# A change to a kernel

A Trainium2 kernel in raw Bass. Each change is traced through the code before it is run; then its result is given, and at the end why.

## The inputs

From the reference program:

~~~python
kernel_name = 'mk_cond_seq_d4_seqx_r4_98c09a'
~~~

The reference program's inputs, by name, type and shape:

~~~text
x: float32 [2, 1024, 256]
cond_1024: float32 [2, 256]
L0_cond_attention_weights: float32 [256, 16]
L0_cond_temperature: float32 [1, 1, 16]
L0_cond_values: float32 [256, 16, 64]
L0_cond_operator: float32 [1024, 256]
L0_cond_ff1: float32 [512, 256]
L0_cond_ff1_bias: float32 [1, 1, 256]
L0_cond_ff2: float32 [256, 256]
L0_cond_ff2_bias: float32 [1, 1, 256]
L0_cond_ln_gamma: float32 [256]
L0_cond_ln_beta: float32 [256]
L1_cond_norm1_w: float32 [256]
L1_cond_film1_w: float32 [256, 512]
L1_cond_film1_b: float32 [512]
L1_cond_q_w: float32 [256, 256]
L1_cond_q_b: float32 [256]
L1_cond_k_w: float32 [256, 256]
L1_cond_k_b: float32 [256]
L1_cond_v_w: float32 [256, 256]
L1_cond_v_b: float32 [256]
L1_cond_proj_w: float32 [256, 256]
L1_cond_proj_b: float32 [256]
L1_cond_norm2_w: float32 [256]
L1_cond_film2_w: float32 [256, 512]
L1_cond_film2_b: float32 [512]
L1_cond_mlp_w1: float32 [256, 1024]
L1_cond_mlp_b1: float32 [1024]
L1_cond_mlp_w2: float32 [1024, 256]
L1_cond_mlp_b2: float32 [256]
L2_cond_ln_g: float32 [256]
L2_cond_ln_b: float32 [256]
L2_cond_Wg: float32 [256, 256]
L2_cond_bg: float32 [256]
L2_cond_Wb: float32 [256, 256]
L2_cond_bb: float32 [256]
L2_cond_Wqkv: float32 [768, 256]
L2_cond_bqkv: float32 [768]
L2_cond_Wp: float32 [256, 256]
L2_cond_bp: float32 [256]
L2_cond_W1: float32 [1024, 256]
L2_cond_b1: float32 [1024]
L2_cond_W2: float32 [256, 1024]
L2_cond_b2: float32 [256]
L3_cond_W_ada: float32 [256, 256]
L3_cond_b_ada: float32 [256]
L3_cond_ln1_g: float32 [256]
L3_cond_ln1_b: float32 [256]
L3_cond_Wqkv: float32 [3072, 256]
L3_cond_qn_g: float32 [64]
L3_cond_qn_b: float32 [64]
L3_cond_kn_g: float32 [64]
L3_cond_kn_b: float32 [64]
L3_cond_Wout: float32 [256, 1024]
L3_cond_mlp_g: float32 [256]
L3_cond_mlp_b: float32 [256]
L3_cond_Wgate: float32 [8, 256]
L3_cond_fc1s: float32 [8, 1024, 256]
L3_cond_b1s: float32 [8, 1024]
L3_cond_fc2s: float32 [8, 256, 1024]
L3_cond_b2s: float32 [8, 256]
~~~

## The kernel

This version passes the check below. Parts that the changes do not touch are left out, as marked.

~~~python
from contextlib import ExitStack
import concourse.bass as bass
from concourse import mybir
F32 = mybir.dt.float32
BF16 = mybir.dt.bfloat16
F32R = mybir.dt.float32r
U32 = mybir.dt.uint32
ALU = mybir.AluOpType
ACT = mybir.ActivationFunctionType
AX = mybir.AxisListType
P = 128
B, S, D = 2, 1024, 256
T = B * S // P
TB = S // P
KF = D // P
C = 512
NC = B * S // C
TC = C // P
H = 16
PASSES = ((0, 0), (0, 1), (1, 0))
E = 8
CAP = B * S // E
CT = CAP // P
class Semaphores:
    def __init__(self, nc):
        self.nc, self.held = nc, []
# ... lines 27 to 35 left out
class Stage:
    def __init__(self, nc, sems, name):
        self.nc, self.sems, self.name, self.ctx = nc, sems, name, ExitStack()
# ... lines 39 to 43 left out
    def sb(self, name, shape, dt=F32):
        return self.ctx.enter_context(self.nc.sbuf_tensor(f"{self.name}_{name}", shape, dt))
    def ps(self, name, shape=(P, C), dt=F32):
# ... lines 47 to 51 left out
class Film:
    M = 2 * D // P
    def __init__(self, s, g, w, banks):
        self.g, self.w, self.banks, M = g, w, banks, self.M
        self.fw = [s.sb(f"film_w{i}", [P, KF, 2 * D]) for i in range(2)]
        self.fb = [s.sb(f"film_b{i}", [P, M]) for i in range(2)]
        self.nw = [s.sb(f"film_n{i}", [P, KF]) for i in range(2)]
        self.raw = s.sb("film_raw", [P, 2, M, B])
        self.loaded, self.summed, self.read, self.made = (s.sem(f"film_{n}") for n in ("loaded", "summed", "read", "made"))
    def sp_load(self, sp):
        w = self.w
        for kf in range(KF):
# ... lines 64 to 92 left out
class LaterGains:
    HD = 64
    def __init__(self, s, g, w2, w3, film, banks):
        self.g, self.w2, self.w3, self.film, self.banks = g, w2, w3, film, banks
        self.wgT, self.wbT, self.waT = (s.sb(f"later_{n}", [P, KF, D]) for n in ("wgT", "wbT", "waT"))
        self.condB = s.sb("later_condB", [P, KF, B, P])
        self.lg, self.lb, self.bg, self.bb, self.ba, self.l1b, self.l1g = (
            s.sb(f"later_{n}", [P, KF]) for n in ("lg", "lb", "bg", "bb", "ba", "l1b", "l1g"))
        self.rlg, self.rlb, self.rbg, self.rbb = (s.sb(f"later_{n}", [P, D]) for n in ("rlg", "rlb", "rbg", "rbb"))
        self.gm, self.bt = s.sb("later_gm", [P, KF, B]), s.sb("later_bt", [P, KF, B])
        self.rg = s.sb("later_rg", [P, B, D])
        self.sc = s.sb("later_silu", [P, KF, B])
        self.loaded, self.kept, self.spread, self.silus, self.cols, self.rows, self.step_, self.read = (
            s.sem(f"later_{n}") for n in ("loaded", "kept", "spread", "silu", "col_sums", "row_sums", "step", "read"))
        self.steps = 0
# ... lines 108 to 166 left out
            self.step(dve, dve.tensor_scalar(g["shift3"][:, k, :], colb[:, (2 * KF + k) * B:(2 * KF + k + 1) * B],
                                             self.ba[:, k:k + 1], self.l1b[:, k:k + 1], ALU.add, ALU.add))
        dve.tensor_copy(g["gain3"][:, :, :], self.l1g[:, :].unsqueeze(2).broadcast_to([P, KF, B])).then_inc(self.read, 1)
# ... lines 170 to 189 left out
class CentredWeights:
    HD = 64
    NQ = 3 * H * 64
    def __init__(self, s, g, w):
        self.g, self.w = g, w
        self.raw = s.sb("centre_raw", [P, self.NQ])
        self.tree, self.mean = s.sb("centre_tree", [P, 2 * H, self.HD // 2]), s.sb("centre_mean", [P, 2 * H])
        self.sums = 0
        self.loaded, self.kept, self.totals, self.means, self.centred, self.rounded, self.rest = (
            s.sem(f"centre_{n}") for n in ("loaded", "kept", "totals", "means", "centred", "rounded", "rest"))
# ... lines 200 to 211 left out
    def pool_centre(self, pool, k):
# ... lines 213 to 226 left out
        for i in range(3):
            at = slice(i * 2 * C, (i + 1) * 2 * C)
            hi, lo = (self.g[n][:, k * self.NQ + i * 2 * C:k * self.NQ + (i + 1) * 2 * C] for n in ("w3hi", "w3lo"))
# ... lines 230 to 232 left out
def layer0(nc, sems, g, x, w, w1, w2, w3, nt):
    EPS_ATT, EPS_LN = 1e-30, 1e-6
    FT = H * 64 // P
    with Stage(nc, sems, "l0") as s:
        X, xT = g["X"], g["xT"]
        aw = s.sb("aw", [P, KF, H])
        val = [s.sb(f"val_{n}", [P, KF, H * 64], F32R) for n in ("hi", "lo")]
        op = [s.sb(f"op_{n}", [P, FT, D], F32R) for n in ("hi", "lo")]
        ff1 = s.sb("ff1", [P, 2 * KF, D])
        ff1o = [s.sb(f"ff1o_{n}", [P, KF, D], F32R) for n in ("hi", "lo")]
# ... lines 243 to 248 left out
        cp = [s.sb(f"csum_{n}", [P, KF, C], F32R) for n in ("hi", "lo")]
# ... lines 250 to 257 left out
        ap = [s.sb(f"aT_{n}", [P, 3, C], F32R) for n in ("hi", "lo")]
        oT = s.sb("oT", [P, KF, C])
        oTp = [s.sb(f"oT_{n}", [P, KF, C], F32R) for n in ("hi", "lo")]
# ... lines 261 to 281 left out
        ident = g["ident"]
# ... lines 283 to 439 left out
        def _(pe):
# ... lines 441 to 450 left out
            def score(c):
# ... lines 452 to 546 left out
        def _(dve):
# ... lines 548 to 580 left out
            PIECES = 4
# ... lines 582 to 624 left out
            for c in range(NC):
# ... lines 626 to 660 left out
                for t in range(TC):
# ... lines 662 to 664 left out
                    to = X if c == NC - 1 else res
                    dve.tensor_tensor(to[:, tt, :], bank[4 + t // 2][:, (t % 2) * D:(t % 2 + 1) * D], res[:, tt, :],
                                      ALU.add).then_inc(f2d, 1)
class NormTurn:
    def __init__(self, s, X, gain, shift, ident, banks, eps, mean=True, bufs=2, name="norm"):
        self.X, self.gain, self.shift, self.ident, self.banks = X, gain, shift, ident, banks
        self.eps, self.mean, self.bufs = eps, mean, bufs
        self.st, self.mv = s.sb(f"{name}_st", [P, T, 6]), s.sb(f"{name}_mv", [P, T, 2])
        self.rstd, self.sq = s.sb(f"{name}_rstd", [P, T]), s.sb(f"{name}_sq", [P, T])
        self.xn = s.sb(f"{name}_xn", [P, 2 * TC, D])
        self.out = s.sb(f"{name}_out", [P, bufs, KF, C])
        self.chain, self.inverse, self.root = s.sem(f"{name}_chain"), s.sem(f"{name}_inverse"), s.sem(f"{name}_root")
        self.normed, self.turned, self.ready = s.sem(f"{name}_normed"), s.sem(f"{name}_turned"), s.sem(f"{name}_ready")
        self.steps = 0
# ... lines 679 to 721 left out
        for kf in range(KF):
# ... lines 723 to 728 left out
        for kf in range(KF):
# ... lines 730 to 734 left out
class CarriedNorm(NormTurn):
    FIRST, SMALL = slice(0, TC * D), 3840
    def __init__(self, sems, carry, X, eps, mean, name):
        self.X, self.eps, self.mean, self.bufs, self.steps = X, eps, mean, 2, 0
        at = self.SMALL
        self.xnA = carry[:, self.FIRST].rearrange("p (t d) -> p t d", d=D)
        self.st = carry[:, at:at + 6 * T].rearrange("p (t n) -> p t n", n=6)
        self.mv = carry[:, at + 6 * T:at + 8 * T].rearrange("p (t n) -> p t n", n=2)
        self.rstd, self.sq = carry[:, at + 8 * T:at + 9 * T], carry[:, at + 9 * T:at + 10 * T]
        self.chain, self.inverse, self.root, self.normed, self.turned, self.ready = (sems.sem(f"{name}_{n}") for n in (
            "chain", "inverse", "root", "normed", "turned", "ready"))
    def attach(self, s, gain, shift, ident, banks):
        self.gain, self.shift, self.ident, self.banks = gain, shift, ident, banks
# ... lines 748 to 757 left out
def layer1_qkv(nc, sems, g, w, norm):
    with Stage(nc, sems, "l1qkv") as s:
        full, vf = s.sb("qk", [P, 2 * KF, C]), s.sb("v", [P, TC, D])
        X = g["X"]
# ... lines 762 to 767 left out
        nt = norm.attach(s, g["gain"][:, 0], g["shift"][:, 0], g["ident"], bank[0:2])
        chain0, inverse0, root0, gained0, done0 = (s.sem(f"l0_{n}") for n in ("chain", "inverse", "root", "gained", "done"))
        loaded, scaled, qks, qkc, vs, vc, qkh, qkl, vh, vl = (s.sem(n) for n in (
            "loaded", "bias_scaled", "qk_sum", "qk_copied", "v_sum", "v_copied", "qk_hi", "qk_lo", "v_hi", "v_lo"))
# ... lines 772 to 884 left out
def layer1_attention(nc, sems, g, w, nt):
    with Stage(nc, sems, "l1att") as s:
        X, qp, kp, vp, ident = g["X"], g["qp"], g["kp"], g["vp"], g["ident"]
        wp, bp = s.sb("wp", [P, KF, D]), g["l1_bp"]
        prob = s.sb("prob", [P, 2, S])
        pT = [s.sb(f"pT_{n}", [P, 2, TB, C], F32R) for n in ("hi", "lo")]
        oT = g["l1_oT"]
        nmax, total, inv = (s.sb(n, [P, T]) for n in ("nmax", "total", "inv"))
        score = [s.ps(f"score{i}", (P, S)) for i in range(2)]
        ring = [s.ps(f"ring{i}") for i in range(2)]
        ob = [s.ps(f"out{i}") for i in range(KF)]
        (loaded, xbs, scores, maxes, exps, filled, his, emptied, outs, outc, inverse) = (s.sem(n) for n in (
            "loaded", "bias_added", "scores", "maxes", "exps", "ring_filled", "turned_hi", "ring_emptied", "out_sum",
            "out_copied", "inverse"))
# ... lines 899 to 1006 left out
        def _(act):
            def high(t):
                for half in range(2):
# ... lines 1010 to 1013 left out
                    act.activation(place(0, t, half), ring[use % 2][:, :].rearrange("p (k q) -> p k q", k=TC),
                                   ACT.Copy).then_inc(his, 1)
            for t in range(T + 1):
# ... lines 1017 to 1027 left out
                if t >= 1 and t % TC == 0:
# ... lines 1029 to 1031 left out
                    for m in range(KF):
                        act.wait_ge(outs, gr * KF + m + 1)
                        act.activation(oT[:, m, :], ob[m][:, :], ACT.Copy).then_inc(outc, 1)
def layer1_mlp(nc, sems, g, w, w2nd, norm, nxt):
    F = 4 * D // P
    with Stage(nc, sems, "l1mlp") as s:
        X = g["X"]
# ... lines 1039 to 1042 left out
        yp = [s.sb(f"y_{n}", [P, 2, F, C], F32R) for n in ("hi", "lo")]
        w1p = [s.sb(f"w1_{n}", [P, KF, 4 * D], F32R) for n in ("hi", "lo")]
        w2p = [s.sb(f"w2_{n}", [P, F, D], F32R) for n in ("hi", "lo")]
        xp = [s.sb(f"x_{n}", [P, 2, KF, C], F32R) for n in ("hi", "lo")]
        bank = [s.ps(f"bank{i}") for i in range(8)]
        nt = norm.attach(s, g["gain"][:, 1], g["shift"][:, 1], g["ident"], bank[0:2])
# ... lines 1049 to 1052 left out
        wloaded, loaded = [s.sem(f"w{i + 1}_loaded") for i in range(2)], s.sem("biases_loaded")
# ... lines 1054 to 1059 left out
        def _(sp):
# ... lines 1061 to 1065 left out
            for to, src in ((g["w2qkvT"], w2nd["WqkvT"]), (g["w2pT"], w2nd["WpT"])):
                sp.dma_start(to.rearrange("p (k n) -> p k n", k=KF), src.rearrange("(k p) n -> p k n", p=P)).then_inc(kept, 16)
# ... lines 1068 to 1071 left out
        def _(pool):
            pool.wait_ge(xhs, KF)
            for q, (src, hi, lo) in enumerate(quarters):
# ... lines 1075 to 1077 left out
                pool.tensor_tensor(lo, src, hi.bitcast(F32), ALU.subtract).then_inc(wls, 1)
            pool.wait_ge(loaded, 32)
            for c in range(NC):
# ... lines 1081 to 1084 left out
                for j in range(F):
                    n = c * F + j
                    pool.wait_ge(yhs, n + 1)
                    pool.tensor_tensor(yp[1][:, c % 2, j, :], y[:, n % 4, :], yp[0][:, c % 2, j, :].bitcast(F32),
                                       ALU.subtract).then_inc(yls, 1)
        @block.scalar
        def _(act):
            def high(quads):
                for q in quads:
                    src, hi, lo = quarters[q]
                    if q >= 2:
                        act.wait_ge(wloaded[q // 4], 16)
                    act.activation(hi, src, ACT.Copy).then_inc(whs, 1)
# ... lines 1098 to 1119 left out
        def _(pe):
            nt.pe_turn(pe, 0)
            def down(c):
# ... lines 1123 to 1154 left out
        def _(dve):
            def split(c):
# ... lines 1157 to 1161 left out
                for kf in range(KF):
                    dve.wait_ge(xhs, c * KF + kf + 1)
                    dve.tensor_tensor(xp[1][:, c % 2, kf, :], nt.out[:, c % 2, kf, :], xp[0][:, c % 2, kf, :].bitcast(F32),
                                      ALU.subtract).then_inc(xls, 1)
# ... lines 1166 to 1172 left out
            for q in range(2):
                src, hi, lo = quarters[q]
                dve.wait_ge(whs, q + 1)
                dve.tensor_tensor(lo, src, hi.bitcast(F32), ALU.subtract).then_inc(first_lo, 1)
            nt.dve_stats(dve, 3)
            split(0)
            for c in range(NC):
                for j in range(F):
# ... lines 1181 to 1188 left out
                    if j == 2 and c + 1 < NC:
                        split(c + 1)
# ... lines 1191 to 1193 left out
                    residual(c - 1)
            dve.wait_ge(downc, (NC - 1) * TC)
            nxt.dve_stats(dve, 2)
            dve.wait_ge(nt.turned, 3 * KF)
# ... lines 1198 to 1220 stand in the diff
        self.ob = [s.ps(f"out{i}") for i in range(2)]
        self.loaded = [s.sem(f"loaded{i}") for i in range(2)]
        self.vloaded = [s.sem(f"v_loaded{i}") for i in range(2)]
        self.stored = [s.sem(f"stored{i}") for i in range(2)]
        (self.scores, self.maxes, self.exps, self.invs, self.scaled, self.turned, self.emptied_d, self.emptied_a,
         self.outs, self.ocopied) = (s.sem(n) for n in (
             "scores", "maxes", "exps", "inverses", "scaled", "turned", "emptied_by_dve", "emptied_by_act",
             "out_sum", "out_copied"))
        self.q, self.k = parts
    def need(self, eng, sem, value):
        if value > 0:
            eng.wait_ge(sem, value)
    PREFETCH, ROUND = H + 4, 5 * TB
    def sp_program(self, sp):
        def load(n):
# ... lines 1236 to 1242 stand in the diff
            sp.dma_start(self.vs[:, n % 2, :, :],
                         self.V[b, :, :, at:at + self.hd].rearrange("k p c -> p k c")).then_inc(self.vloaded[n % 2], 16)
        def store(n):
# ... lines 1246 to 1252 stand in the diff
        for n in range(self.N + 2):
            if n + 1 < self.N:
                load(n + 1)
            if n >= 2:
# ... lines 1257 to 1259 left out
            if 0 <= n - self.PREFETCH < NC // B * self.side.LOADS:
                if n == self.PREFETCH:
                    for u in range(2):
                        sp.wait_ge(self.stored[u], 16 * H)
                self.side.sp_load(sp, *divmod(n - self.PREFETCH, self.side.LOADS))
        for u in range(2):
            sp.wait_ge(self.stored[u], 16 * self.N)
    def pe_program(self, pe):
        def score(g):
            n, t = divmod(g, TB)
            u = n % 2
# ... lines 1271 to 1281 stand in the diff
            self.need(pe, self.emptied_d, g)
            self.need(pe, self.emptied_a, g)
            for kk in range(TB):
                for half in range(2):
                    r = slice(half * P // 2, (half + 1) * P // 2)
                    mm = pe.transpose(self.ring[half][:, kk * P // 2:(kk + 1) * P // 2],
                                      self.prob[r, g % 4, kk * P:(kk + 1) * P], self.ident[r, r])
                    if kk == TB - 1:
                        mm.then_inc(self.turned, 1)
        def mix(n, kk):
            if kk == 0:
# ... lines 1293 to 1295 left out
                self.need(pe, self.ocopied, n - 1)
            for c in range(2):
                mm = pe.matmul(self.ob[n % 2][c * self.hd:(c + 1) * self.hd, :], self.vs[:, n % 2, kk, :],
# ... lines 1299 to 1301 left out
        for g in range(TB * self.N + self.LAG + TB):
            if g < TB * self.N:
                score(g)
# ... lines 1305 to 1310 left out
    def empty(self, eng, g, half):
        n, t = divmod(g, TB)
        eng.wait_ge(self.turned, 2 * g + half + 1)
        if t == 0:
            self.need(eng, self.outs, n - 1)
        at = t * P + half * P // 2
        dst = self.pT[:, n % 2, :, at:at + P // 2]
        src = self.ring[half][:, :].rearrange("p (k q) -> p k q", k=TB)
        if half == 0:
            eng.tensor_copy(dst, src).then_inc(self.emptied_d, 1)
        else:
            eng.activation(dst, src, ACT.Copy).then_inc(self.emptied_a, 1)
    def dve_program(self, dve):
        for g in range(TB * self.N + self.LAG):
            if g < TB * self.N:
                t = g % TB
                dve.wait_ge(self.scores, g + 1)
                self.need(dve, self.exps, g - 3)
                dve.tensor_reduce(self.nmax[:, t % 4:t % 4 + 1], self.score[t % 2][:, :], AX.X, ALU.max,
                                  negate=True).then_inc(self.maxes, 1)
            if 1 <= g <= TB * self.N:
                q = (g - 1) % 4
                dve.wait_ge(self.exps, g)
                self.need(dve, self.scaled, g - 4)
                dve.reciprocal(self.inv[:, q:q + 1], self.total[:, q:q + 1]).then_inc(self.invs, 1)
            if g >= self.LAG:
                self.empty(dve, g - self.LAG, 0)
# ... lines 1338 to 1345 stand in the diff
            if g < TB * self.N:
                q = g % 4
                act.wait_ge(self.maxes, g + 1)
                self.need(act, self.turned, 2 * (g - 3))
                self.need(act, self.invs, g - 3)
                act.activation(self.prob[:, q, :], self.score[g % 2][:, :], ACT.Exp, bias=self.nmax[:, q:q + 1],
                               accum_out=self.total[:, q:q + 1]).then_inc(self.exps, 1)
            n, k = divmod(g - 2 * TB, TB)
# ... lines 1354 to 1363 left out
def load_pair(sp, tiles, parts, m, hd, loaded):
    (K, Q), (q, k) = tiles, parts
    for h in range(2):
        n, r = 2 * m + h, 64 * h
        sp.dma_start(Q[r:r + 2 * hd, :].bitcast(F32), q[n, :, :, :].rearrange("p d s -> (p d) s")).then_inc(loaded, 16)
        sp.dma_start(K[r + hd:r + 3 * hd, :].bitcast(F32), k[n, :, :, :].rearrange("p d s -> (p d) s")).then_inc(loaded, 16)
        sp.dma_start(Q[r + 2 * hd:r + 3 * hd, :].bitcast(F32), q[n, 0, :, :]).then_inc(loaded, 16)
        sp.dma_start(K[r:r + hd, :].bitcast(F32), k[n, 0, :, :]).then_inc(loaded, 16)
class NarrowPairs:
# ... lines 1373 to 1376 left out
    LOADS = 8
    STORES = 5
    SPLIT = 48
    def __init__(self, s, parts, V, out, ident, hd, vscale, tiles, pending):
        self.V, (self.out, self.sums), self.hd, self.vscale = V, out, hd, vscale
        self.mw = 32
        (self.K, self.Q), self.pending = tiles, pending
        self.Q = self.Q + [s.sb("Q3", [P, S], F32R)]
        self.vs = s.sb("vs", [P, self.SLOTS, 2, TB, self.mw])
        self.pT = s.sb("pT", [P, 4, 2, S])
        self.osb = s.sb("osb", [P, 2, C])
        self.nm = s.sb("nm", [P, 2, 2 * TB])
        self.parts_nm = s.sb("nm_parts", [P, 4 * TB], F32R)
        self.shift = s.sb("shift", [P, 4 * TB])
        self.rowb = [s.ps(f"rowb{i}", (P, S)) for i in range(2)]
        self.score = [s.ps(f"score{i}") for i in range(3)]
        self.ob = s.ps("out")
        self.loaded = [s.sem(f"loaded{i}") for i in range(self.SLOTS)]
        self.stored = [s.sem(f"stored{i}") for i in range(2)]
        (self.constants, self.staged, self.rowsums, self.maxes, self.high, self.split, self.turned, self.shifted,
         self.scores, self.exps, self.mixed, self.ocopied) = (s.sem(n) for n in (
             "v_constants", "v_staged", "row_scores", "maxima", "maxima_hi", "maxima_lo", "maxima_turned",
             "shift_in_stack", "scores", "exps", "mixed", "out_copied"))
        self.q, self.k = parts
    def need(self, eng, sem, value):
        if value > 0:
            eng.wait_ge(sem, value)
# ... lines 1404 to 1408 left out
    def sp_program(self, sp):
        hd = self.hd
# ... lines 1411 to 1414 left out
        def store(m):
            o = m % 2
            sp.wait_ge(self.ocopied, m + 1)
            for h in range(2):
                for c in range(2):
                    r = self.mw * (2 * h + c)
                    sp.dma_start(self.out[2 * m + h, :, c * C:(c + 1) * C], self.osb[r:r + hd, o, :]).then_inc(self.stored[o], 16)
            sp.dma_start(self.sums[2 * m:2 * m + 2, :].rearrange("a (c w) -> (a c) w", w=C),
                         self.osb[hd:P:self.mw, o, :]).then_inc(self.stored[o], 16)
# ... lines 1424 to 1431 left out
        for sem, value in self.pending:
            sp.wait_ge(sem, value)
        self.side.sp_load(sp, 0)
        for m in self.TURNS:
# ... lines 1436 to 1446 left out
            if m == self.N - 3:
                sp.wait_ge(self.staged, self.N)
                for u in range(2):
                    sp.wait_ge(self.stored[u], 16 * self.STORES * self.N // 4)
# ... lines 1451 to 1454 left out
        for u in range(2):
            sp.wait_ge(self.stored[u], 16 * self.STORES * self.N // 2)
    def pe_program(self, pe):
# ... lines 1458 to 1476 left out
        def score(m, k, h, c):
# ... lines 1478 to 1482 left out
            pe.matmul(self.score[v % 3][:, :], self.K[u][r:r + self.SPLIT + 2, k * P:(k + 1) * P],
                      self.Q[u][r:r + self.SPLIT + 2, c * C:(c + 1) * C], start=True, stop=True).then_inc(self.scores, 1)
# ... lines 1485 to 1515 left out
    def dve_program(self, dve):
        for m in self.TURNS:
            for k in range(TB):
# ... lines 1519 to 1528 left out
                if tr == TB - 1:
# ... lines 1530 to 1532 left out
                    parts = self.parts_nm[:, :].rearrange("p (h a t) -> p h a t", h=2, a=2)
                    dve.tensor_copy(parts[:, :, 0, :], nm).then_inc(self.high, 1)
                    dve.wait_ge(self.high, mr + 1)
                    dve.tensor_tensor(parts[:, :, 1, :], nm, parts[:, :, 0, :].bitcast(F32), ALU.subtract).then_inc(self.split, 1)
                    dve.wait_ge(self.split, mr + 1)
# ... lines 1538 to 1541 left out
    def act_program(self, act):
        def ocopy(m):
            act.wait_ge(self.mixed, TB * (m + 1))
            self.need(act, self.stored[m % 2], 16 * self.STORES * (m // 2))
            act.activation(self.osb[:, m % 2, :], self.ob[:, :], ACT.Copy).then_inc(self.ocopied, 1)
# ... lines 1547 to 1574 left out
def layer2_qkv(nc, sems, g, w, norm):
    HD = D // H
    with Stage(nc, sems, "l2qkv") as s:
        X, V, wT = g["X"], g["V2"], g["w2qkvT"]
# ... lines 1579 to 1581 left out
        hi, lo = s.sb("hi", [P, 2, 4, C], F32R), s.sb("lo", [P, 2, 4, C], F32R)
        ones, early = s.sem("k_ones"), s.sem("first_pairs")
        bank = [s.ps(f"bank{i}") for i in range(8)]
        nt = norm.attach(s, g["gain2"], g["shift2"], g["ident"], bank[0:2])
        sums, fulls, his, los, stored, vs, vc = (s.sem(n) for n in (
# ... lines 1587 to 1657 left out
        def _(dve):
# ... lines 1659 to 1661 left out
            def split(c):
# ... lines 1663 to 1680 left out
def heads_stage(nc, sems, g, name, form, parts, V, out, hd, vscale, side, tiles, pending, first=None):
    with Stage(nc, sems, name) as s:
        heads = form(s, parts, V, out, g["ident"], hd, vscale, tiles, pending)
# ... lines 1684 to 1700 left out
class HeadsToTokens:
    J = H * 64 // P
    PIECES, LOADS = J * D // C, 4
    def __init__(self, sems, g, out):
        self.out, self.raw, self.wT = out, g["o3T"], g["w3oT"]
        self.parts = [g["w3o_hi"], g["w3o_lo"]]
        self.loaded = [sems.sem(f"l3o_loaded{c}") for c in range(NC)]
        self.high, self.split = sems.sem("l3o_weights_hi"), sems.sem("l3o_weights_lo")
# ... lines 1709 to 1713 left out
    def pool_split(self, pool, i):
        at = slice(i * C, (i + 1) * C)
        pool.tensor_copy(self.parts[0][:, at], self.wT[:, at]).then_inc(self.high, 1)
        pool.wait_ge(self.high, i + 1)
        pool.tensor_tensor(self.parts[1][:, at], self.wT[:, at], self.parts[0][:, at].bitcast(F32), ALU.subtract).then_inc(self.split, 1)
def project_out(nc, sems, g, name, o):
    J, W = o.J, 32
    with Stage(nc, sems, name) as s:
        X, ident = g["X"], g["ident"]
        parts = [s.sb(f"oT_{n}", [P, 2, J, C], F32R) for n in ("hi", "lo")]
# ... lines 1724 to 1726 left out
        tb = [s.ps(f"turned{kf}") for kf in range(KF)]
# ... lines 1728 to 1744 left out
        def _(act):
            def copy(c):
                for kf in range(KF):
# ... lines 1748 to 1750 left out
                    act.activation(xT[:, c % 2, kf, :], tb[kf][:, :], ACT.Copy).then_inc(xcopied, 1)
            for c in range(NC):
                act.wait_ge(o.loaded[c], 16 * o.LOADS)
                if c >= 2:
                    act.wait_ge(sums, (c - 1) * 2)
                for j in range(J):
                    act.activation(parts[0][:, c % 2, j, :], o.raw[:, c % 2, j, :], ACT.Copy).then_inc(his, 1)
# ... lines 1758 to 1761 left out
        def _(pe):
# ... lines 1763 to 1775 left out
            pe.wait_ge(o.split, o.PIECES)
# ... lines 1777 to 1802 left out
        def _(dve):
            def low(c):
                for j in range(J):
# ... lines 1806 to 1808 left out
                    dve.tensor_tensor(parts[1][:, c % 2, j, :], o.raw[:, c % 2, j, :], parts[0][:, c % 2, j, :].bitcast(F32),
                                      ALU.subtract).then_inc(los, 1)
# ... lines 1811 to 1824 left out
class ResultsL2:
    HD, J = D // H, KF
    SB = H * S // P
    def __init__(self, sems, g, out, w):
        (self.out, self.total), self.g, self.w = out, g, w
        V = g["V2"]
        early = V[:, 0:H, :, :].rearrange("p n t d -> p (n t d)")
        late = g["w2qkvT"]
        self.oT = [[early[:, i * C:(i + 1) * C] for i in range(4)],
                   [late[:, i * C:(i + 1) * C] for i in range(3)] + [g["l2_oT"][:, :]]]
        self.inv = V[:, H:2 * H, :, :].rearrange("p n t d -> p (n t d)").rearrange("p (c j w) -> p c j w", c=NC // B, j=self.J)
        self.bl, self.xbs = sems.sem("l2o_bias_loaded"), sems.sem("l2o_bias_added")
        self.sl, self.inverted, self.kept = ([sems.sem(f"l2o_{n}{b}") for b in range(B)] for n in ("sums", "inverted", "inverses_kept"))
        self.loaded, self.inv_loaded = ([sems.sem(f"l2o_{n}{c}") for c in range(NC)] for n in ("loaded", "inverses_loaded"))
        self.divided = sems.sem("l2o_divided")
# ... lines 1840 to 1846 left out
    def pool_bias(self, pool):
        X = self.g["X"]
# ... lines 1849 to 1861 left out
    def sp_inverses(self, sp, b):
# ... lines 1863 to 1865 left out
        for c in range(b * NC // B, (b + 1) * NC // B):
            if b == 1:
                sp.wait_ge(self.divided, NC // B * self.J)
            n, at = P // self.HD, c * C % S
            for j in range(self.J):
                src = self.g["inverses"][b * H + j * n:b * H + (j + 1) * n, at:at + C]
                sp.dma_start(self.inv[:, c % (NC // B), j, :],
                             src.unsqueeze(1).broadcast_to([n, self.HD, C])).then_inc(self.inv_loaded[c], 16)
    def dve_divide(self, dve, c):
        dve.wait_ge(self.loaded[c], 16 * self.J)
        dve.wait_ge(self.inv_loaded[c], 16 * self.J)
        for j in range(self.J):
# ... lines 1878 to 1887 stand in the diff
        if c >= self.bufs:
# ... lines 1889 to 1903 stand in the diff
    HD, W = 64, H * 64
    OUT, LATER = {1: 2, 5: 3}, {2: 1, 6: 2, 10: 3}
    J, wo, eps = o.J, g["w2pT"], 1e-5
    with Stage(nc, sems, "l3qkv") as s:
# ... lines 1908 to 1914 stand in the diff
        vsb, sq = [s.sb("v", [P, W])[:, :], spare[:, 2 * W:3 * W]], spare[:, 0:2 * W]
        xn = s.sb("xn", [P, 2 * W])
        ss, rstd = s.sb("ss", [P, 2, 2 * H]), s.sb("rstd", [P, 2, 2 * H])
        st2, mv2, rstd2 = s.sb("l2_st", [P, T, 6]), s.sb("l2_mv", [P, T, 2]), s.sb("l2_rstd", [P, T])
        heps = s.sb("head_eps", [P, 1])
        full = s.sb("full", [P, 2, W])
        early = s.sem("first_head")
        (sums, copied, squared, vs, vc, ch, inverse, root, normed, turned, fulls, his, los) = (s.sem(n) for n in (
            "qk_sum", "qk_copied", "squared", "v_sum", "v_copied", "chain", "inverse", "root", "normed", "turned",
            "full", "hi", "lo"))
        outs, added, ln2, inverse2, root2, scaled2, shifted2, done2, epsd = (s.sem(f"l2_{n}") for n in (
            "product", "added", "chain", "inverse", "root", "scaled", "shifted", "done", "head_eps"))
        stored, vstored = [s.sem(f"stored{i}") for i in range(2)], [s.sem(f"v_stored{i}") for i in range(2)]
        block = s.block()
        @block.sync
        def _(sp):
            o.sp_results(sp, 1)
            o.sp_inverses(sp, 1)
            for tt in range(T):
# ... lines 1934 to 1936 left out
                for i in range(2):
                    for part, src, made in ((0, hi, his), (1, lo, los)):
                        sp.wait_ge(made, 2 * tt + i + 1)
                        sp.dma_start(g["q3k3"][i][part, b * H:(b + 1) * H, :, at:at + P].rearrange("(j a) d s -> (a d) j s", a=2),
                                     src[:, i, :].bitcast(F32).rearrange("p (j s) -> p j s", j=8)).then_inc(stored[i], 16)
                if tt == TB:
# ... lines 1943 to 1950 stand in the diff
                n = 2 * tt + i
                pe.wait_ge(normed, tt + 1)
                if n >= 1:
                    pe.wait_ge(fulls, n)
                for j in range(8):
                    for h in range(2):
                        r = slice(h * P // 2, (h + 1) * P // 2)
                        mm = pe.transpose(tb[:, h * C + j * P // 2:h * C + (j + 1) * P // 2],
                                          xn[r, i * W + j * P:i * W + (j + 1) * P], ident[r, r])
# ... lines 1960 to 1969 left out
            out(0, sumb[0])
            out(1, sumb[1])
            nt.pe_turn(pe, 0)
            pe.wait_ge(added, TC)
            for tt in range(T):
                c, t = divmod(tt, TC)
                if t == 0:
                    nt.wait_split(pe, c)
                for j in range(6):
                    i, half = divmod(j, 2)
                    if tt == 0 and j == 2:
                        pe.wait_ge(added, 2 * TC)
                    if tt >= 1 and half == 0:
                        if i < 2:
                            pe.wait_ge(squared, (tt - 1) * 2 + i + 1)
                        else:
# ... lines 1986 to 1992 stand in the diff
                        mm.then_inc(sums if i < 2 else vs, 1)
                    if j == 0 and tt in LATER:
                        pe.wait_ge(fulls, 2 * (tt - 1))
                        nt.pe_turn(pe, LATER[tt])
                    if j == 1 and tt in OUT:
                        pe.wait_ge(vc, tt)
                        out(OUT[tt], sumb[2])
# ... lines 2000 to 2010 left out
        def _(act):
            def root_l2(c):
                cs = slice(c * TC, (c + 1) * TC)
# ... lines 2014 to 2019 left out
            def round_hi(tt, i):
                act.wait_ge(fulls, 2 * tt + i + 1)
                if tt >= 1:
                    act.wait_ge(stored[i], tt * 32)
                act.activation(hi[:, i, :], full[:, i, :], ACT.Copy).then_inc(his, 1)
            for tt in range(T):
# ... lines 2026 to 2031 left out
                for i in range(2):
                    act.wait_ge(sums, tt * 2 + i + 1)
                    act.activation(qk[:, tt % 2, i * W:(i + 1) * W], sumb[i][:, :], ACT.Copy).then_inc(copied, 1)
                    if tt >= 1 and i == 0:
                        act.wait_ge(inverse, tt)
                    act.activation(sq[:, i * W:(i + 1) * W], sumb[i][:, :], ACT.Square).then_inc(squared, 1)
# ... lines 2038 to 2044 left out
                act.activation(vsb[tt % 2], sumb[2][:, :], ACT.Copy).then_inc(vc, 1)
# ... lines 2046 to 2048 left out
                act.activation(rstd[:, tt % 2, :], ss[:, tt % 2, :], ACT.Sqrt, bias=heps[:, 0:1], scale=1.0 / HD).then_inc(root, 1)
# ... lines 2050 to 2061 left out
        def _(dve):
# ... lines 2063 to 2093 left out
            def centre(c):
                if c >= 2:
                    dve.wait_ge(nt.turned, (c - 1) * KF)
                for t in range(TC):
                    tt = c * TC + t
                    dve.scalar_tensor_tensor(nt.xn[:, c % 2 * TC + t, :], X[:, tt, :], mv2[:, tt, 0:1],
                                             g["rgain2"][:, tt // TB, :], ALU.subtract, ALU.mult).then_inc(scaled2, 1)
# ... lines 2101 to 2124 left out
            for tt in range(T):
# ... lines 2126 to 2129 left out
                dve.tensor_reduce(ss[:, u, :], sq[:, :].rearrange("p (n d) -> p n d", d=HD), AX.X, ALU.add).then_inc(inverse, 1)
# ... lines 2131 to 2134 left out
                dve.tensor_tensor(xn[:, :].rearrange("p (n d) -> p n d", d=HD),
                                  qk[:, u, :].rearrange("p (n d) -> p n d", d=HD),
                                  rstd[:, u, :].unsqueeze(2).broadcast_to([P, 2 * H, HD]), ALU.mult).then_inc(normed, 1)
# ... lines 2138 to 2158 left out
        def _(pool):
# ... lines 2160 to 2166 left out
            for tt in range(T):
                if tt - 1 in OUT:
                    shift(OUT[tt - 1])
                for i in range(2):
                    if tt >= 1:
                        pool.wait_ge(stored[i], tt * 32)
                    pool.wait_ge(his, 2 * tt + i + 1)
                    pool.tensor_tensor(lo[:, i, :], full[:, i, :], hi[:, i, :].bitcast(F32), ALU.subtract).then_inc(los, 1)
class ExpertWeights:
    F = 4 * D // P
    QW = 4
    def __init__(self, nc, sems, sb, w):
        self.w = w
        F = self.F
        self.n1, self.n2 = sb("moe_n1", [P, 2, KF * 4 * D]), sb("moe_n2", [P, 2, F * D])
        self.w1T = [sb(f"moe_w1T_{n}", [P, 2, KF * 4 * D], F32R) for n in ("hi", "lo")]
        self.w2T = [sb(f"moe_w2T_{n}", [P, 2, F * D], F32R) for n in ("hi", "lo")]
        self.loaded = [[sems.sem(f"moe_w{m + 1}_loaded{i}") for i in range(2)] for m in range(2)]
        self.high = [sems.sem(f"moe_w{m + 1}_hi") for m in range(2)]
        self.split = [sems.sem(f"moe_w{m + 1}_lo") for m in range(2)]
    def load(self, sp, e, m):
        if e >= 2:
            sp.wait_ge(self.split[m], (e - 1) * self.QW)
        dst, src = ((self.n1, "fc1T"), (self.n2, "fc2T"))[m]
        to = dst[:, e % 2, :].rearrange("p (k n) -> p k n", n=self.w[src].shape[2])
        sp.dma_start(to, self.w[src][e, :, :].rearrange("(k p) n -> p k n", p=P)).then_inc(self.loaded[m][e % 2], 16)
    def round_high(self, act, e, m, q):
        if q == 0:
            act.wait_ge(self.loaded[m][e % 2], 16 * (e // 2 + 1))
        act.activation(self.place(0, e, m, q), self.raw(e, m, q), ACT.Copy).then_inc(self.high[m], 1)
# ... lines 2197 to 2206 left out
def layer3_experts(nc, sems, g, w, out, ew):
    VALS = 6
# ... lines 2209 to 2213 left out
    with Stage(nc, sems, "choose") as s:
        X, ident = g["X"], g["ident"]
# ... lines 2216 to 2227 left out
        cnt, off, need = s.sb("cnt", [P, 2]), s.sb("off", [P, 4]), s.sb("need", [P, 1])
# ... lines 2229 to 2238 left out
        part = s.sb("part", [P, 2, CT, VALS])
# ... lines 2240 to 2250 left out
        gp = [s.sb(f"gT_{n}", [P, 2, KF, CAP], F32R) for n in ("hi", "lo")]
        res = spare[:, 1, :].rearrange("p (u h d) -> p u h d", u=2, h=CT)
        yp = [s.sb(f"y_{n}", [P, 2, F, CAP], F32R) for n in ("hi", "lo")]
        tb, db = bank[0], bank[1]
# ... lines 2255 to 2350 left out
        def _(pe):
# ... lines 2352 to 2383 left out
            def up(e):
# ... lines 2385 to 2404 left out
            def down(e):
# ... lines 2406 to 2468 left out
        def _(dve):
# ... lines 2470 to 2476 left out
            dve.tensor_tensor(lg[:, :, :], lv, mx[:, :].unsqueeze(2).broadcast_to([P, T, E]), ALU.subtract).then_inc(exped, 1)
# ... lines 2478 to 2539 left out
            def mark(e):
                at = posT[:, e * T:(e + 1) * T].unsqueeze(2).broadcast_to([P, T, VALS])
                for half, op in ((0, ALU.is_lt), (1, ALU.is_ge)):
                    dve.scalar_tensor_tensor(valh[:, e, :, half, :], at, float(P), val[:, e, :, :], op, ALU.mult).then_inc(halved, 1)
# ... lines 2544 to 2547 left out
            def indices(e):
                p_ = part[:, e % 2, :, :]
# ... lines 2550 to 2552 left out
                dve.tensor_tensor(idx[:, e, :], p_[:, :, 0], p_[:, :, 1], ALU.add).then_inc(indexed, 1)
# ... lines 2554 to 2558 left out
            def tokens(e):
                for kf in range(KF):
# ... lines 2561 to 2564 left out
                    dve.tensor_tensor(gp[1][:, e % 2, kf, :], gT[:, e % 2, kf, :], gp[0][:, e % 2, kf, :].bitcast(F32),
                                      ALU.subtract).then_inc(gls, 1)
# ... lines 2567 to 2610 left out
def build(nc, d, out):
# ... lines 2612 to 2617 left out
    with ExitStack() as always:
        def sb(ctx, name, shape, dt=F32):
            g[name] = ctx.enter_context(nc.sbuf_tensor(name, shape, dt))
        g = {}
        sb(always, "X", [P, T, D])
        sb(always, "ident", [P, P])
# ... lines 2624 to 2626 left out
        for name, shape in (("mlpg", [P, KF]), ("mlpb", [P, KF]), ("headln", [P, 4]), ("gain2", [P, KF, B]),
                            ("shift2", [P, KF, B]), ("gain3", [P, KF, B]), ("shift3", [P, KF, B]), ("wgateT", [P, KF * E]),
                            ("cgate", [P, E, CT])):
# ... lines 2630 to 2639 left out
        with ExitStack() as layer2:
# ... lines 2641 to 2658 left out
            with Semaphores(nc) as sems, ExitStack() as c:
                with ExitStack() as c2:
                    for name, shape in (("qp", [P, KF, B * S]), ("kp", [P, KF, B * S]), ("vp", [P, T, D])):
                        g[name] = [c2.enter_context(nc.sbuf_tensor(f"l1_{name}_{n}", shape, F32R)) for n in ("hi", "lo")]
                    layer1_qkv(nc, sems, g, w[1], norm1)
                    layer1_attention(nc, sems, g, w[1], norm2)
                layer1_mlp(nc, sems, g, w[1], w[2], norm2, norm3)
            with ExitStack() as weights3:
# ... lines 2667 to 2672 stand in the diff
                        sb(qkv3, "w3lo", [P, KF * 3 * H * 64], F32R)
                        with ExitStack() as c:
                            sb(c, "V2", [P, B * H, TB, D // H])
                            with ExitStack() as pairs:
                                for n in ("l2K0", "l2K1", "l2Q0", "l2Q1"):
                                    sb(pairs, n, [P, S], F32R)
                                g["l2K"] = [g["l2K0"], g["l2K1"], g["q3first"][:, 0, :], g["q3first"][:, 1, :]]
                                g["l2Q"] = [g["l2Q0"], g["l2Q1"], g["k3first"][:, :, :].rearrange("p a c -> p (a c)")]
# ... lines 2681 to 2683 left out
                                            lambda s: CentredWeights(s, g, w[3]), (g["l2K"], g["l2Q"]), g["l2_pending"], first)
                            layer3_qkv(nc, sems, g, w[3], first)
                    for name, shape, dt in (("o3T", [P, 2, H * 64 // P, C], F32), ("w3o_hi", [P, H * 64 // P * D], F32R),
                                            ("w3o_lo", [P, H * 64 // P * D], F32R)):
# ... lines 2688 to 2694 stand in the diff
                ew = ExpertWeights(nc, sems, lambda n, shape, dt=F32: c1.enter_context(nc.sbuf_tensor(n, shape, dt)), w[3])
                layer3_experts(nc, sems, g, w[3], rows_out, ew)
def kernel(**inputs):
    import numpy as np
# ... lines 2699 to 2704 left out
    for name in names:
        a = np.ascontiguousarray(np.swapaxes(inputs[name], -1, -2) if name in turned else inputs[name])
        arrays[f"in_{name}"] = a
        d[name] = nc.dram_tensor(f"in_{name}", a.shape, mybir.dt.from_np(a.dtype), kind="ExternalInput").ap()
# ... lines 2709 to 2712 left out
~~~

## The check

Each version is built for the chip and then run in the instruction-level simulator with its race detector on. The run must end, and the outputs must be finite and agree with the reference within bounds. A version can fail by a data race, a semaphore race, a deadlock, NaN or inf, wrong values, a read of memory that it has not written, or a refusal by the build. The simulator fills memory that was never written with NaN and refuses most reads of bytes that still belong to an earlier tile. The race detector takes semaphore waits and drains, with what follows from them, as order. Queue order serves between TensorE's matmuls and transposes, except in the row-tile case below; on another engine it does not order a compute instruction's write after an earlier compute instruction's read, whatever the distance. It also counts as data races, when nothing orders them, two engines on one PSUM bank and 32-partition quadrant, reads included; two matmuls from different row tiles of one tiling mode into one bank and quadrant; and two Pool instructions in which different Q7 cores both read or both write the same 16 partitions, the cores being counted from each operand's start partition. A wait on an engine's compute instruction covers its earlier compute instructions. Most reads of SBUF or PSUM bytes last written under another tensor's name are refused, padding included.

## Change 1, to the kernel above

~~~diff
--- before.py
+++ after.py
@@ -1198,23 +1198,30 @@
             nxt.dve_norm(dve, 0)
             residual(NC - 1)
 def load_head_part(sp, tiles, parts, n, part, hd, loaded):
-    (K, Q), (q, k) = tiles, parts
-    p_, c = divmod(part, 2)
-    r = slice(c * hd, (c + 1) * hd)
-    sp.dma_start(Q[r, p_, :].bitcast(F32), q[p_, n, :, :]).then_inc(loaded, 16)
-    sp.dma_start(K[r, p_, :].bitcast(F32), k[p_, n, :, c * C:(c + 1) * C]).then_inc(loaded, 16)
+    (K, KL, Q), (q, k) = tiles, parts
+    up, down = slice(0, hd), slice(hd, 2 * hd)
+    if part < 2:
+        r = (up, down)[part]
+        sp.dma_start(Q[r, 0, :].bitcast(F32), q[part, n, :, :]).then_inc(loaded, 16)
+        sp.dma_start(K[r, :, :].rearrange("p a c -> p (a c)").bitcast(F32), k[0, n, :, :]).then_inc(loaded, 16)
+    elif part == 2:
+        sp.dma_start(Q[down, 1, :].bitcast(F32), q[0, n, :, :]).then_inc(loaded, 16)
+    else:
+        for c, r in enumerate((up, down)):
+            sp.dma_start(KL[r, :].bitcast(F32), k[1, n, :, c * C:(c + 1) * C]).then_inc(loaded, 16)
 class Heads:
     LAG = 3
     N = B * H
-    LOADS = 8
+    LOADS = 7
     def __init__(self, s, parts, V, out, ident, hd, vscale, tiles, pending):
         self.V, self.out, self.ident, self.hd, self.vscale = V, out, ident, hd, vscale
         self.pending = pending
-        self.K, self.Q = ([t, s.sb(n, shape, F32R)] for t, n, shape in zip(tiles, "KQ", ([P, 2, C], [P, 2, S])))
         self.vs = s.sb("vs", [P, 2, TB, hd])
+        self.Q = [tiles[2], s.sb("Q", [P, 2, S], F32R)]
         self.prob = s.sb("prob", [P, 4, S])
         self.pT = s.sb("pT", [P, 2, TB, S])
-        self.osb = s.sb("osb", [P, 2, C])
+        self.K, self.KL = [tiles[0], s.sb("K", [P, 2, C], F32R)], [tiles[1], s.sb("KL", [P, C], F32R)]
+        self.osb = s.sb("osb", [P, C])
         self.nmax, self.total, self.inv = (s.sb(n, [P, 4]) for n in ("nmax", "total", "inv"))
         self.score = [s.ps(f"score{i}", (P, S)) for i in range(2)]
         self.ring = [s.ps(f"ring{i}") for i in range(2)]
@@ -1236,7 +1243,7 @@
             u = n % 2
             self.need(sp, self.scores, TB * (n - 1))
             for part in range(4):
-                load_head_part(sp, (self.K[u], self.Q[u]), (self.q, self.k), n, part, self.hd, self.loaded[u])
+                load_head_part(sp, (self.K[u], self.KL[u], self.Q[u]), (self.q, self.k), n, part, self.hd, self.loaded[u])
         def load_v(n):
             b, at = n // H, n % H * self.hd
             self.need(sp, self.outs, n - 1)
@@ -1246,7 +1253,7 @@
             sp.wait_ge(self.ocopied, n + 1)
             for c in range(2):
                 sp.dma_start(self.out[n, :, c * C:(c + 1) * C],
-                             self.osb[c * self.hd:(c + 1) * self.hd, n % 2, :]).then_inc(self.stored[n % 2], 16)
+                             self.osb[c * self.hd:(c + 1) * self.hd, :]).then_inc(self.stored[n % 2], 16)
         load_v(0)
         for sem, value in self.pending:
             sp.wait_ge(sem, value)
@@ -1271,11 +1278,13 @@
             if t == 0:
                 self.need(pe, self.loaded[u], (n // 2 + u) * 16 * self.LOADS)
             self.need(pe, self.exps, g - 1)
-            for i, (x, y) in enumerate(PASSES):
-                for c in range(2):
-                    r = slice(c * self.hd, (c + 1) * self.hd)
-                    mm = pe.matmul(self.score[t % 2][:, c * C:(c + 1) * C], self.Q[u][r, x, t * P:(t + 1) * P],
-                                   self.K[u][r, y, :], start=i == 0, stop=i == 2)
+            for c in range(2):
+                pe.matmul(self.score[t % 2][:, c * C:(c + 1) * C], self.Q[u][:, 0, t * P:(t + 1) * P],
+                          self.K[u][:, c, :], start=True, stop=False)
+            for c in range(2):
+                r = slice(c * self.hd, (c + 1) * self.hd)
+                mm = pe.matmul(self.score[t % 2][:, c * C:(c + 1) * C], self.Q[u][r, c, t * P:(t + 1) * P],
+                               self.KL[u][r, :], start=False, stop=True)
             mm.then_inc(self.scores, 1)
         def turn(g):
             pe.wait_ge(self.scaled, g + 1)
@@ -1338,8 +1347,8 @@
     def act_program(self, act):
         def ocopy(n):
             act.wait_ge(self.outs, n + 1)
-            self.need(act, self.stored[n % 2], 32 * (n // 2))
-            act.activation(self.osb[:, n % 2, :], self.ob[n % 2][:, :], ACT.Copy).then_inc(self.ocopied, 1)
+            self.need(act, self.stored[(n + 1) % 2], 32 * ((n + 1) // 2))
+            act.activation(self.osb[:, :], self.ob[n % 2][:, :], ACT.Copy).then_inc(self.ocopied, 1)
         for g in range(TB * self.N + self.LAG + 2 * TB):
             if self.LAG <= g < TB * self.N + self.LAG:
                 self.empty(act, g - self.LAG, 1)
@@ -1878,10 +1887,11 @@
             o = self.piece(c, j)
             dve.tensor_tensor(o, o, self.inv[:, c % (NC // B), j, :], ALU.mult).then_inc(self.divided, 1)
 class NormTurnParts(NormTurn):
-    def __init__(self, *args, **kw):
+    def __init__(self, first_low, *args, **kw):
         super().__init__(*args, **kw)
         s, name = args[0], kw.get("name", "norm")
-        self.parts = [s.sb(f"{name}_{n}", [P, self.bufs, KF, C], F32R) for n in ("hi", "lo")]
+        self.hi, lo = s.sb(f"{name}_hi", [P, self.bufs, KF, C], F32R), s.sb(f"{name}_lo", [P, self.bufs * KF - 1, C], F32R)
+        self.lo = [[first_low[:, :] if n == 0 else lo[:, n - 1, :] for n in range(u * KF, (u + 1) * KF)] for u in range(self.bufs)]
         self.written, self.split = s.sem(f"{name}_written"), s.sem(f"{name}_split")
     def act_scale(self, act, c):
         b = c * C // S
@@ -1889,15 +1899,17 @@
             act.wait_ge(self.split, (c - self.bufs + 1) * KF)
         for kf in range(KF):
             act.wait_ge(self.turned, c * KF + kf + 1)
-            for to, sem in ((self.out[:, c % self.bufs, kf, :], self.written), (self.parts[0][:, c % self.bufs, kf, :], self.ready)):
+            for to, sem in ((self.out[:, c % self.bufs, kf, :], self.written), (self.hi[:, c % self.bufs, kf, :], self.ready)):
                 act.activation(to, self.banks[kf][:, :], ACT.Identity, bias=self.shift[:, kf, b:b + 1],
                                scale=self.gain[:, kf, b:b + 1]).then_inc(sem, 1)
     def dve_split(self, dve, c):
         for kf in range(KF):
             dve.wait_ge(self.written, c * KF + kf + 1)
             dve.wait_ge(self.ready, c * KF + kf + 1)
-            dve.tensor_tensor(self.parts[1][:, c % self.bufs, kf, :], self.out[:, c % self.bufs, kf, :],
-                              self.parts[0][:, c % self.bufs, kf, :].bitcast(F32), ALU.subtract).then_inc(self.split, 1)
+            dve.tensor_tensor(self.lo[c % self.bufs][kf], self.out[:, c % self.bufs, kf, :],
+                              self.hi[:, c % self.bufs, kf, :].bitcast(F32), ALU.subtract).then_inc(self.split, 1)
+    def part(self, x, c, kf):
+        return self.lo[c % self.bufs][kf] if x else self.hi[:, c % self.bufs, kf, :]
     def wait_split(self, eng, c):
         eng.wait_ge(self.split, (c + 1) * KF)
 def layer3_qkv(nc, sems, g, w, o):
@@ -1908,7 +1920,7 @@
         X, wp, ident = g["X"], (g["w3hi"], g["w3lo"]), g["ident"]
         tb = s.ps("turns", (P, W))
         sumb = [s.ps(f"{n}_sum", (P, W)) for n in ("q", "k", "v")]
-        nt = NormTurnParts(s, X, g["gain3"], g["shift3"], ident, [tb[:, kf * C:(kf + 1) * C] for kf in range(KF)], 1e-5)
+        nt = NormTurnParts(g["k3lo"], s, X, g["gain3"], g["shift3"], ident, [tb[:, kf * C:(kf + 1) * C] for kf in range(KF)], 1e-5)
         qk = s.sb("qk", [P, 2, 2 * W])
         hi, lo = s.sb("hi", [P, 2, W], F32R), s.sb("lo", [P, 2, W], F32R)
         spare = g["V2"][:, :, :, :].rearrange("p n t d -> p (n t d)")
@@ -1943,8 +1955,8 @@
                     for i in range(2):
                         sp.wait_ge(stored[i], TB * 32)
                 if TB < tt <= TB + 4:
-                    load_head_part(sp, (g["k3first"], g["q3first"]), g["q3k3"], 0, tt - TB - 1, HD, early)
-            sp.wait_ge(early, 8 * 16)
+                    load_head_part(sp, (g["k3first"], g["k3lo"], g["q3first"]), g["q3k3"], 0, tt - TB - 1, HD, early)
+            sp.wait_ge(early, 7 * 16)
         @block.tensor
         def _(pe):
             def turn(tt, i):
@@ -1986,7 +1998,7 @@
                             pe.wait_ge(vc, tt)
                     for kf in range(KF):
                         for p_, (x, y) in enumerate(PASSES):
-                            mm = pe.matmul(sumb[i][:, half * C:(half + 1) * C], nt.parts[x][:, c % 2, kf, t * P:(t + 1) * P],
+                            mm = pe.matmul(sumb[i][:, half * C:(half + 1) * C], nt.part(x, c, kf)[:, t * P:(t + 1) * P],
                                            wp[y][:, (kf * 6 + j) * C:(kf * 6 + j + 1) * C],
                                            start=kf == 0 and p_ == 0, stop=kf == KF - 1 and p_ == 2)
                     if half:
@@ -2667,6 +2679,7 @@
                 sb(weights3, "w3oT", [P, H * 64 // P * D])
                 sb(weights3, "k3first", [P, 2, C], F32R)
                 sb(weights3, "q3first", [P, 2, S], F32R)
+                sb(weights3, "k3lo", [P, C], F32R)
                 with Semaphores(nc) as sems:
                     with ExitStack() as qkv3:
                         sb(qkv3, "w3hi", [P, KF * 3 * H * 64], F32R)
@@ -2688,7 +2701,7 @@
                         sb(weights3, name, shape, dt)
                     o = HeadsToTokens(sems, g, o3)
                     heads_stage(nc, sems, g, "l3h", Heads, g["q3k3"], g["v3"], o3, 64, 1.0, lambda s: o,
-                                (g["k3first"], g["q3first"]), g["l3_pending"])
+                                (g["k3first"], g["k3lo"], g["q3first"]), g["l3_pending"])
                     project_out(nc, sems, g, "l3o", o)
         with Semaphores(nc) as sems:
             with ExitStack() as c1:
~~~

### Trace

1. Hunks in order.
- `load_head_part` takes `(K, KL, Q)` and issues 2, 2, 1 and 2 DMAs for parts 0 to 3. `LOADS` goes from 8 to 7.
- In `Heads.__init__` the allocation order becomes vs, Q, prob, pT, K, KL, osb. `osb` shrinks to `[P, C]`, and KL is new.
- `store` and `ocopy` use the single osb with a different `stored` wait.
- `score` issues two 128-row matmuls, then two 64-row matmuls.
- `NormTurnParts` takes `first_low` and gains `part()`.
- `layer3_qkv` passes `k3lo` both to the norm and to the early load, and waits for 7*16.
- `build` adds `k3lo` and extends the tiles tuple.

2. Arithmetic of the scores. Parts 0 and 1 give Q[0:64,0] = q_hi and Q[64:128,0] = q_lo, with k_hi over all 1024 columns in both halves of K. The first matmul of column half c contracts 128 rows, giving q_hi·k_hi + q_lo·k_hi. Part 2 gives Q[64:128,1] = q_hi. Part 3 gives KL[0:64] = k_lo columns 0..511 and KL[64:128] = k_lo columns 512..1023. The second matmul reads `self.Q[u][r, c, ...]`: c=0 reads Q[0:64,0] = q_hi, and c=1 reads Q[64:128,1] = q_hi. All three passes are present. Q[0:64,1] is never written, and no matmul reads it.

3. PSUM. `score` is [P, 1024] fp32, so c picks one of two banks. Each bank gets one `start=True` matmul on all 128 output partitions, then one `start=False`, so no group clears another's bits. Are there two row tiles in one bank? Bank c=1 gets a 128-row matmul and then one on rows 64..127. The stated rule counts different row tiles of one tiling mode, and these are two modes. The two 64-row tiles go to different banks. The Trainium skill's PSUM page likewise limits its measured collision to row tiles of one mode. It does not say how a change of mode is ordered, so a small doubt stays here.

4. Load counts. Buffer u=1 at n=1 needs (0+1)*16*7 = 112, and the four parts raise 2+2+1+2 = 7 increments of 16. Head 2 needs 112 on `loaded[0]`, head 3 needs 224 on `loaded[1]`. Head 0 needs 0, being preloaded with `early` at 7*16. Overwrite: load(n) waits for scores 8(n-1), carried by the last 64-row matmul of head n-2. TensorE matmuls complete in program order, so KL and K reads are finished.

5. Is `k3lo` overwritten while still serving as the norm's low part? `lo[0][0]` is k3lo, used by chunks 0 and 2 (tt 0..3 and 8..11). The other three indices map to lo[:,0..2], matching the `bufs*KF - 1 = 3` rows. Part 3 is issued at tt = TB+4 = 12, after SP waited for his and los of 2*12+i+1. Those follow fulls of tt=12, which follow normed and the sums of tt=12. PE issues all of tt=11, v columns included, before them. Chunk 3 uses lo[1]. The DVE write of chunk 2 precedes those matmuls through `wait_split`. The reuse is ordered.

6. Arguments: `first_low` is named first, so `args[0]` is still s. `part(x, c, kf)` yields [P, 512] for both values of x, and the slice t*P fits. The parts' order agrees with PASSES (x=1 low).

7. Single osb. ocopy(n) must follow store(n-1), whose parity is (n+1)%2. n=0 needs 0. n=1 needs stored[0] ≥ 32, which is store 0. n=2 needs stored[1] ≥ 32, store 1. n=3 needs stored[0] ≥ 64, stores 0 and 2. n=31 needs stored[0] ≥ 512, which is all 16 even stores. Each value is the total issued so far on that semaphore, because store(n+1) waits for ocopied n+2. No later increment can fill the count.

8. Could that wait deadlock? From `if n >= 2`, store(n-1) appears to stand in SP iteration n+1, though its call line is left out. load(n+2) before it needs scores 8(n+1). ACT reaches ocopy(n) only at g ≥ 16+8n, having done exps well past 8(n+1). A v load for head n+1 or n+2 needs outs n or n+1 at most, and ocopy(n) has already waited for outs n+1. SP therefore proceeds. At n=PREFETCH=20 SP waits for 256. ocopy(17) already waited for stored[0] ≥ 288 and ocopy(16) for stored[1] ≥ 256, so the value is ordered. The final 512 each holds.

9. The reordering of tensors matters because l3qkv's last stores are only awaited through `pending`, after `load_v(0)`, while score(0) starts at once. Offsets are taken in bytes from the end of w3lo, assuming a stack allocator. o3T, w3o_hi and w3o_lo take 32768+8192+8192 = 49152, the size of w3hi plus w3lo, so Heads starts where V2 was. In l3qkv:
- V2 is 0..16384, with the odd v source at 8192..12288.
- The norm takes 640+8192+8192+8192+6144 and ends at 47744; qk ends at 64128.
- The store sources are hi 64128..72320, lo to 80512 and v to 84608.

In Heads:
- vs is 0..4096, Q 4096..12288, prob ..28672.
- pT is 28672..94208 with its n=0 half ending at 61440.
- K ends at 98304, KL at 100352, osb at 102400.

10. What is touched before `pending`? vs at 0..4096 lies on sq, which only engines used. prob lies on V2's tail and norm tensors. pT's first half ends at 61440, below 64128. The second half, over hi, lo and v, is written only at n=1, after `loaded[1]` reaches 112 by DMAs issued behind the pending waits. Q, over the odd v source, is also loaded behind them. The small nmax, total and inv lie past 102400, clear of every store source. The new order fits the shorter norm.

11. Space. In l3qkv, k3lo adds 2048 and lo drops 2048. In Heads, k3lo and KL add 4096 and osb drops 2048, a growth of 2048. The layer 2 stages grow by 2048. Totals depend on tensors left out; the visible Heads parts come to about 191 thousand bytes plus the layer2 tensors, against about 213 thousand. No overflow is shown.

12. Operands. `K[r, :, :].rearrange(...)` is contiguous in the row and starts at partition 0 or 64, matching k[0, n] of 64×1024. Matmul operands share start partitions, 0 or 64. The DVE subtract reads SBUF at partition 0 throughout.

13. Weighing. No fault was followed to its end. The riskiest access is the early DMA into `k3lo`, closed by `sp.wait_ge(made, 2 * tt + i + 1)` at tt=12. Next comes pT over in-flight store sources, closed by the offsets and the loaded[1] wait. Residual doubts are unseen space and the mixed row modes. The forecast is that it will pass.

Verdict before the run: it passes the check (chance of passing: 82 in 100).

### Result

The version passed the check. It also gave the right result on a Trainium2 chip.

## Why change 1 passed

A near version failed with a data race:

~~~text
RaceCondition: Single-core race (core 0)
WRITE(l3h_prob) without proper synchronization with prior op READ(V2) that updates l3qkv_v_stored1 to 128, but this WRITE only waited on l3qkv_v_stored1 >= 112. The prior op is SDMA packets on HWDGE queue of SP (qSPDynamicHW) engines 0,1,2,3,4,5,6,7,8,9,10,11,12,13,14,15 (#542 on engine 0).
Prior Instruction I-10713 :  SP DMACopy wait:S[l3qkv_v_copied]>=16 out=[dt.float32@l3_v_set+1966080:[[1024, 128], [1, 1024]]] in=[dt.float32@V2_set+2048:[[4096, 128], [1, 1024]]] queue=qSPDynamicHW mode=Copy oob_is_err=True cce_op=AluOpType.bypass single_packet=False ant_dge_precooked=True  update:S[l3qkv_v_stored1]+=16
[cut]
~~~

From that version to this one:

~~~diff
--- before.py
+++ after.py
@@ -1218,8 +1218,8 @@
         self.pending = pending
         self.vs = s.sb("vs", [P, 2, TB, hd])
+        self.Q = [tiles[2], s.sb("Q", [P, 2, S], F32R)]
         self.prob = s.sb("prob", [P, 4, S])
         self.pT = s.sb("pT", [P, 2, TB, S])
-        self.K, self.KL, self.Q = ([t, s.sb(n, shape, F32R)] for t, n, shape in zip(
-            tiles, ("K", "KL", "Q"), ([P, 2, C], [P, C], [P, 2, S])))
+        self.K, self.KL = [tiles[0], s.sb("K", [P, 2, C], F32R)], [tiles[1], s.sb("KL", [P, C], F32R)]
         self.osb = s.sb("osb", [P, C])
         self.nmax, self.total, self.inv = (s.sb(n, [P, 4]) for n in ("nmax", "total", "inv"))
~~~

The tightest place is the start of the `l3h` stage. Its tensors reuse the bytes of V2 and the `l3qkv` tensors, and `load_v(0)` and head 0's compute run ahead of the waits in `self.pending`. The odd v buffer is `spare[:, 2 * W:3 * W]`, bytes 8192 to 12288 of V2; the message's `V2_set+2048` in fp32 elements agrees.

In the near version `prob` followed `vs` directly and took 4096 to 20480, so its slot 1 lay exactly on that source. The message names this pair: WRITE(l3h_prob) waited only for `l3qkv_v_stored1` at 112, while the prior DMA read of V2 brings it to 128. Slot 1 is the likely writer.

Here `self.Q = [tiles[2], s.sb("Q", [P, 2, S], F32R)]` stands before `prob`. The new Q takes 4096 to 12288 and covers the source. It belongs to head 1, and `load(1)` is issued only after `sp.wait_ge(sem, value)` over `self.pending`. `prob` starts at 12288, clear of the read. The rule, from the message and the stated check, is that a compute write over bytes an unfinished DMA of SP still reads needs a wait from which that DMA's completion follows, such as one for its full count.

The trace in hindsight. The forecast was right. Steps 9 and 10 decided it: they lay both stages out in bytes, put the odd v source at 8192..12288 under Q, and note that Q is loaded "behind them", the pending waits. Recounted, 47744, 84608, 61440 and 102400 all hold. The pass settles, for the checker, step 3's doubt about a 128-row matmul followed by a 64-row one in a bank, and step 11's doubt about space; the right result on the chip supports the former there. Step 11 rested on left-out tensors, step 9 assumed a stack allocator, and step 8 inferred the left-out store call.

To carry over. When a change reorders or resizes tensors in a stage that reuses the bytes of a stage whose stores may still be in flight, lay both out in bytes and check that whatever is written before the waits for those stores misses every store source.
